# A change to a kernel

A Trainium2 kernel in raw Bass for eight cores. Each change is traced through the code before it is run; then its result is given, and at the end why.

## The inputs

From the reference program:

~~~python
kernel_name = 'mk_prb_d1_jaxref_1024_09bb2d'
def setup_inputs(seed: int = 0):
    np.random.seed(seed)
    _w = jnp.asarray
    def _L0_attn_setup():
        import jax, jax.numpy as jnp
        from jax import lax
        import numpy as np
        import math
        EMBED_DIM = 1024
        NUM_HEADS = 16
        REDUCTION = 2
        key = jax.random.key(seed)
        ks = jax.random.split(key, 11)
        B, N, C = (2, 4096, EMBED_DIM)
        s = 1.0 / math.sqrt(C)
        return {'x': jax.random.normal(ks[0], (B, N, C), jnp.float32), 'q_w': jax.random.normal(ks[1], (C, C), jnp.float32) * s, 'q_b': jax.random.normal(ks[2], (C,), jnp.float32) * s, 'k_w': jax.random.normal(ks[3], (C, C), jnp.float32) * s, 'k_b': jax.random.normal(ks[4], (C,), jnp.float32) * s, 'v_w': jax.random.normal(ks[5], (C, C), jnp.float32) * s, 'v_b': jax.random.normal(ks[6], (C,), jnp.float32) * s, 'conv_w': jax.random.normal(ks[7], (C, 1, 3), jnp.float32) * 0.5, 'conv_b': jax.random.normal(ks[8], (C,), jnp.float32) * 0.1, 'out_w': jax.random.normal(ks[9], (C, C), jnp.float32) * s, 'out_b': jax.random.normal(ks[10], (C,), jnp.float32) * s}
    _L0_attn_in = _L0_attn_setup()
    def _L0_ffn_setup():
        import jax, jax.numpy as jnp
        import numpy as np
        H = 1024
        I = 4096
        E = 4
        LN_EPS = 1e-12
        def _layer_norm(x, gamma, beta, eps=LN_EPS):
            mu = jnp.mean(x, axis=-1, keepdims=True)
            var = jnp.mean(jnp.square(x - mu), axis=-1, keepdims=True)
            return (x - mu) * jax.lax.rsqrt(var + eps) * gamma + beta
        key = jax.random.key(seed)
        ks = jax.random.split(key, 8)
        B, S = (4, 512)
        scale = 0.02
        return {'hidden_states': jax.random.normal(ks[0], (B, S, H), jnp.float32), 'W_router': jax.random.normal(ks[1], (H, E), jnp.float32) * scale, 'W1': jax.random.normal(ks[2], (E, H, I), jnp.float32) * scale, 'b1': jax.random.normal(ks[3], (E, I), jnp.float32) * scale, 'Wo': jax.random.normal(ks[4], (I, H), jnp.float32) * scale, 'bo': jax.random.normal(ks[5], (H,), jnp.float32) * scale, 'ln_gamma': jnp.ones((H,), jnp.float32), 'ln_beta': jnp.zeros((H,), jnp.float32)}
    _L0_ffn_in = _L0_ffn_setup()
    _d = {
        "L0_attn_x": _L0_attn_in["x"],
        "L0_attn_q_w": _L0_attn_in["q_w"],
        "L0_attn_q_b": _L0_attn_in["q_b"],
        "L0_attn_k_w": _L0_attn_in["k_w"],
        "L0_attn_k_b": _L0_attn_in["k_b"],
        "L0_attn_v_w": _L0_attn_in["v_w"],
        "L0_attn_v_b": _L0_attn_in["v_b"],
        "L0_attn_conv_w": _L0_attn_in["conv_w"],
        "L0_attn_conv_b": _L0_attn_in["conv_b"],
        "L0_attn_out_w": _L0_attn_in["out_w"],
        "L0_attn_out_b": _L0_attn_in["out_b"],
        "L0_ffn_W_router": _L0_ffn_in["W_router"],
        "L0_ffn_W1": _L0_ffn_in["W1"],
        "L0_ffn_b1": _L0_ffn_in["b1"],
        "L0_ffn_Wo": _L0_ffn_in["Wo"],
        "L0_ffn_bo": _L0_ffn_in["bo"],
        "L0_ffn_ln_gamma": _L0_ffn_in["ln_gamma"],
        "L0_ffn_ln_beta": _L0_ffn_in["ln_beta"],
    }
    _x0 = _d["L0_attn_x"]
    _d["L0_attn_x"] = jax.random.normal(jax.random.fold_in(jax.random.key(seed), 1), (16, 2048, 1024), dtype=_x0.dtype)
    del _x0
    return _d
~~~

## The kernel

This version passes the check below. Parts that the changes do not touch are left out, as marked.

~~~python
import numpy as np
import contextlib
import concourse.bass as bass
import concourse.mybir as mybir
from concourse.bass_utils import run_bass_kernel_spmd
F32 = mybir.dt.float32
BF16 = mybir.dt.bfloat16
I32 = mybir.dt.int32
U8 = mybir.dt.uint8
AF = mybir.ActivationFunctionType
ALU = mybir.AluOpType
AX = mybir.AxisListType
N_CORES = 8
D = 1024
CC = 8
NE = 4
NIS = 8
# ... lines 18 to 27 left out
class Emitter:
    def __init__(self):
        self.ops = {e: [] for e in ENGS}
    def emit(self, eng, fn, waits=(), incs=()):
        ws = tuple((s, v) for (s, v) in waits if v and v > 0)
# ... lines 33 to 35 left out
    def run(self, eng_name, eng):
        for fn, waits, incs in self.ops[eng_name]:
            for s, v in waits:
# ... lines 39 to 70 left out
        np.asarray(inputs["L0_attn_v_b"], np.float32),
    ], axis=0))
    d["eye"] = np.eye(128, dtype=np.float32)
    d["tri"] = f(np.triu(np.ones((128, 128), np.float32), 1))
    return d
# ... lines 76 to 81 stand in the diff
    NKC = KEYS // 128
    NQB = seq // 512
    NTOK = nb * seq
    TILE = 256
    NJ = (NTOK + NE * (TILE - 1)) // TILE
    NSL = NJ * (TILE // 128)
    NW1SLOT = 6
    NPAIR = NQB * HP
    nc = bass.Bass("TRN2", target_bir_lowering=False)
    def din(name, shape, dt=F32):
        return nc.dram_tensor(name, shape, dt, kind="ExternalInput").ap()
    def dint(name, shape, dt):
        return nc.dram_tensor(name, shape, dt, kind="Internal").ap()
    x_d = din("x", [NTOK, D])
    out_d = nc.dram_tensor("out", [NTOK, D], F32, kind="ExternalOutput").ap()
    qwT_d, kwT_d, vwT_d, owT_d = [din(n, [128, CC * D]) for n in ("qwT", "kwT", "vwT", "owT")]
# ... lines 98 to 101 left out
    b1_d = din("b1", [NE * 128, 32])
    wo_d = din("wo", [NIS, 128, 4 * D])
    rows_d = din("rows", [5, D])
    tri_d, eye_d = din("tri", [128, 128]), din("eye", [128, 128])
    scrW1 = dint("scrW1", [NE * NIS * 128, CC * 512], BF16)
# ... lines 107 to 120 stand in the diff
    sXNB = [mksem(f"sXNB{i}") for i in range(2)]
    sSTL = [mksem(f"sSTL{i}") for i in range(3)]
    sSTS = [mksem(f"sSTS{i}") for i in range(3)]
    sW1 = [mksem(f"sW1_{i}") for i in range(6)]
    sWo = [mksem(f"sWo{i}") for i in range(NIS)]
    sB1 = [mksem(f"sB1_{i}") for i in range(2)]
    sXB = [mksem(f"sXB{i}") for i in range(3)]
    sXG = [mksem(f"sXG{i}") for i in range(2)]
    sXA = [mksem(f"sXA{i}") for i in range(2)]
    sYO = [mksem(f"sYO{i}") for i in range(2)]
    sT, sSC, sV, sG = mksem("sT"), mksem("sSC"), mksem("sV"), mksem("sG")
    own = {"tensor": sT, "scalar": sSC, "vector": sV, "gpsimd": sG}
    E = Emitter()
    K = Tok()
    def op(eng, fn, waits=(), inc=True):
        E.emit(eng, fn, waits=list(waits), incs=[(own[eng], 1)] if inc else [])
        return (own[eng], own[eng].n)
    def dma(eng, fn, sem, waits=()):
        E.emit(eng, fn, waits=list(waits), incs=[(sem, 16)])
        return (sem, sem.n)
# ... lines 141 to 147 left out
    perm = sb("perm", [128, NSL], I32)
# ... lines 149 to 159 left out
    def place(name, shape, dt, off):
        with contextlib.ExitStack() as c:
            if off:
                c.enter_context(nc.sbuf_tensor("pad_" + name, [128, off], U8))
            return c.enter_context(nc.sbuf_tensor(name, shape, dt))
    def bank(name, shape, dt, at):
        with contextlib.ExitStack() as c:
            if at:
                c.enter_context(nc.psum_tensor("pad_" + name, [128, at * 512], F32))
            return c.enter_context(nc.psum_tensor(name, shape, dt))
    KB = 1024
    O_QT, O_KT, O_V, O_OW, O_QW, O_VW, O_KW, O_ROWS = [k * KB for k in (0, 32, 48, 64, 80, 96, 112, 128)]
    O_XNT = 144 * KB
# ... lines 173 to 176 left out
    O_STG = O_RC + 2 * KB
# ... lines 178 to 180 left out
    ow = place("ow", [128, CC * D], BF16, O_OW)
    qw = place("qw", [128, CC * D], BF16, O_QW)
    vw = place("vw", [128, CC * D], BF16, O_VW)
    kw = place("kw", [128, CC * D], BF16, O_KW)
    wrb = place("wrb", [128, NE, D], F32, O_KW)
    row = [place(f"row{i}", [128, D], F32, O_ROWS + i * 4 * KB) for i in range(4)]
    xnT = [place(f"xnT{i}", [128, CC, 520], BF16, O_XNT + i * 8320) for i in range(2)]
# ... lines 188 to 193 left out
    otp = [place(f"otp{i}", [128, HP, 512], BF16, O_OTP + i * 8 * KB) for i in range(2)]
    rc = place("rc", [128, 512], F32, O_RC)
    stg = [place(f"stg{i}", [128, D], F32, O_STG + i * 4 * KB) for i in range(3)]
    ps_s = [bank(f"ps_s{i}", [128, 1024], F32, 2 * i) for i in range(2)]
    ps_q = [bank(f"ps_q{i}", [128, 512], F32, i) for i in range(4)]
    ps_a = [bank(f"ps_a{i}", [128, 512], F32, 4 + 2 * i) for i in range(2)]
    ps_m = [bank(f"ps_m{i}", [128, 512], F32, 5 + 2 * i) for i in range(2)]
    ps_t = {i: bank(f"ps_t{i}", [128, CC, 128], BF16, i) for i in (5, 7)}
    m_const = None
    for dst, src in [(eye_bf, eye_d), (qb_sb, qb_d), (kb_sb, kb_d), (convw_sb, convw_d), (convb_sb, convb_d)]:
        m_const = dma("gpsimd", lambda g, d_=dst, s_=src: g.dma_start(d_[:, :], s_[:, :]), sCONST)
    op("vector", lambda v: v.memset(mhalf[:, :], -0.5))
# ... lines 206 to 213 stand in the diff
    q_last, kv_last, conv_last = {}, {}, {}
    def a_load(gt):
        s_ = ring["n"] % 4
        ring["n"] += 1
        m = dma("sync", lambda s, s_=s_: s.dma_start(row[s_][:, :], x_d[gt * 128:(gt + 1) * 128, :]),
                sX[s_], ring["free"][s_])
        tile_in[gt] = [s_, m]
    def a_stats(gt):
        s_, m = tile_in[gt]
        for h in range(2):
            m2 = op("vector", lambda v, h_=h: v.bn_stats(
                lst[:, s_, 6 * h_:6 * h_ + 6], row[s_][:, h_ * 512:(h_ + 1) * 512]), [m])
        m = op("vector", lambda v: v.bn_aggr(lmv[:, s_, :], lst[:, s_, :]), [m2])
        m = op("vector", lambda v: v.tensor_scalar(
            lrs[:, s_, 0:1], lmv[:, s_, 1:2], LN1_EPS, None, op0=ALU.add), [m])
        m = op("gpsimd", lambda g: g.tensor_tensor(
            lrs[:, s_, 1:2], lrs[:, s_, 0:1], mhalf[:, 0:1], op=ALU.pow), [m])
        tile_in[gt].append(m)
    def a_norm(gt):
        s_, _, m = tile_in[gt]
        x2 = gt % 2
        m = op("vector", lambda v: v.tensor_scalar(
            lrs[:, s_, 2:3], lmv[:, s_, 0:1], lrs[:, s_, 1:2], -1.0, op0=ALU.mult, op1=ALU.mult), [m])
        m1 = op("scalar", lambda s: s.activation(
            row[s_][:, :], row[s_][:, :], AF.Identity, bias=lrs[:, s_, 2:3], scale=lrs[:, s_, 1:2]), [m])
        xn_at[gt] = dma("sync", lambda s: s.dma_start(xn_d[gt * 128:(gt + 1) * 128, :], row[s_][:, :]),
                        sXN[s_], [m1])
        m2 = op("scalar", lambda s: s.copy(xnb[x2][:, :], row[s_][:, :]), [m1] + ring["xnb"][x2])
        xnb_at[gt] = dma("sync", lambda s: s.dma_start(xnb_d[gt * 128:(gt + 1) * 128, :], xnb[x2][:, :]),
                         sXNB[x2], [m2])
        ring["free"][s_] = [xn_at[gt], m2]
        tile_in[gt].append(m2)
    def a_transpose(gt, at):
        b, t = divmod(gt, NT)
        blk, q = t // 4, t % 4
        x2, dst = gt % 2, xnT[(t // 4) % 2]
        gb = b * NQB + blk
        m2 = tile_in[gt][3]
        for cc in range(CC):
            m = op("tensor", lambda t_, c=cc: t_.transpose(
                ps_t[at][:, c, :], xnb[x2][:, c * 128:(c + 1) * 128], eye_bf[:, :]),
                ([m2, m_const] + K.bank[at]) if cc == 0 else [], inc=cc == CC - 1)
        ring["xnb"][x2] = [m, xnb_at[gt]]
        w = [m]
        if gb >= 2:
# ... lines 259 to 274 stand in the diff
    def acc_bank():
        r = qr[0] % 4
        qr[0] += 1
        return r
    xd_free = [[], []]
    conv_m = {}
    def conv(b, blk, cc):
        x = xnT[blk % 2]
        i = cc % 2
# ... lines 284 to 290 stand in the diff
        m = op("vector", lambda v: v.scalar_tensor_tensor(
            ctmp[2 * i + 1][:, :], x[:, cc, 8:519:2], convw_sb[:, 3 * cc + 1:3 * cc + 2], ctmp[2 * i][:, :],
            op0=ALU.mult, op1=ALU.add), [m])
        conv_m[gb] = op("vector", lambda v: v.scalar_tensor_tensor(
            xd[blk % 2][:, cc, :], x[:, cc, 9:520:2], convw_sb[:, 3 * cc + 2:3 * cc + 3], ctmp[2 * i + 1][:, :],
            op0=ALU.mult, op1=ALU.add), [m])
    def q_group(b, blk, oc):
        gb = b * NQB + blk
        r = acc_bank()
        for cc in range(CC):
            m = op("tensor", lambda t, c=cc: t.matmul(
                ps_q[r][:, :], qw[:, c * D + oc * 128:c * D + (oc + 1) * 128], xnT[blk % 2][:, c, 8:520],
                start=(c == 0), stop=(c == CC - 1)),
                ([W["q"], xnt_at[gb]] + K.bank[r]) if cc == 0 else [], inc=cc == CC - 1)
        q_last[gb] = m
        w = [m, m_const] + ([s_last[(b - 1, blk)]] if b else [])
        qev[(b, blk)] = op("scalar", lambda s: s.activation(
            qT[:, blk, oc, :], ps_q[r][:, :], AF.Identity, bias=qb_sb[:, oc:oc + 1]), w)
        K.bank[r] = [qev[(b, blk)]]
    def k_group(b, blk, oc):
        gb = b * NQB + blk
        r = acc_bank()
        for cc in range(CC):
            m = op("tensor", lambda t, c=cc: t.matmul(
                ps_q[r][:, 0:256], kw[:, c * D + oc * 128:c * D + (oc + 1) * 128], xd[blk % 2][:, c, :],
                start=(c == 0), stop=(c == CC - 1)),
                ([W["k"], conv_m[gb]] + K.bank[r]) if cc == 0 else [], inc=cc == CC - 1)
        kv_last["k", gb] = m
        w = [m, m_const] + ([s_last[(b - 1, NQB - 1)]] if b else [])
        kev[(b, blk)] = op("scalar", lambda s: s.activation(
            kT[:, oc, blk * 256:(blk + 1) * 256], ps_q[r][:, 0:256], AF.Identity, bias=kb_sb[:, oc:oc + 1]), w)
        K.bank[r] = [kev[(b, blk)]]
    def v_group(b, blk, kt, oh):
        gb = b * NQB + blk
        r = acc_bank()
        for cc in range(CC):
            m = op("tensor", lambda t, c=cc: t.matmul(
                ps_q[r][:, :], xd[blk % 2][:, c, kt * 128:(kt + 1) * 128],
                vw[:, c * D + oh * 512:c * D + (oh + 1) * 512], start=(c == 0), stop=(c == CC - 1)),
                ([W["v"], conv_m[gb]] + K.bank[r]) if cc == 0 else [], inc=cc == CC - 1)
        kv_last["v", gb] = m
        xd_free[blk % 2] = [m]
        w = [m, W["vb"]] + ([pv_last[b - 1]] if b else [])
        vev[(b, blk)] = op("vector", lambda v: v.tensor_tensor(
# ... lines 335 to 376 stand in the diff
                    accum_out=lg[:, t_ * NE + e_:t_ * NE + e_ + 1]), [m, W["wr"], q_last[(b + 1) * NQB - 1], (sV, sV.n)])
                ring["free"][s_] = [me]
                yield True
        K.router = me
        for e in range(NE):
            dst = masks_all[:, b * NT * NE + e:(b + 1) * NT * NE:NE]
            first = True
            for j in range(NE):
# ... lines 385 to 387 left out
                to = dst if first else mtmp[:, :]
# ... lines 389 to 394 left out
        K.masks = m
    cast = {"n": 0}
    stn = [0]
    stg_free = [[], [], []]
    out_x = {}
    otp_at, op_last = {}, {}
    def load_out_x(gt):
        s_ = stn[0] % 3
        stn[0] += 1
        out_x[gt] = (s_, dma("sync", lambda s: s.dma_start(stg[s_][:, :], x_d[gt * 128:(gt + 1) * 128, :]),
                             sSTL[s_], stg_free[s_]))
    def out_unit(b, qb, u, si):
        tt, oh = divmod(u, 2)
        gt = b * NT + qb * 4 + tt
        for oc in range(CC):
            m = op("tensor", lambda t, o=oc: t.matmul(
                ps_a[si][:, :], otp[qb % 2][:, o, tt * 128:(tt + 1) * 128],
                ow[:, o * D + oh * 512:o * D + (oh + 1) * 512], start=(o == 0), stop=(o == CC - 1)),
                ([otp_at[(b, qb)], W["o"]] + K.bank[4 + 2 * si]) if oc == 0 else [], inc=oc == CC - 1)
        op_last[(b, qb)] = m
        s_, mx = out_x[gt]
        m = op("vector", lambda v: v.tensor_tensor(
            stg[s_][:, oh * 512:(oh + 1) * 512], ps_a[si][:, :], stg[s_][:, oh * 512:(oh + 1) * 512], op=ALU.add),
# ... lines 418 to 432 stand in the diff
            w = [e_at[g - 2]] if g >= 2 else K.bank[2 * (g % 2)] + K.bank[2 * (g % 2) + 1]
            if hp == 0 and kc == 0:
                w = w + [qev[(b, qb)]]
            if g < NKC:
                w = w + [kev[(b, kc // 2)]]
            for h in range(2):
                m = op("tensor", lambda t, h_=h: t.matmul(
                    ps_s[g % 2][:, h_ * 512:(h_ + 1) * 512],
                    kT[64 * h_:64 * (h_ + 1), hp, kc * 128:(kc + 1) * 128],
                    qT[64 * h_:64 * (h_ + 1), qb, hp, :], start=True, stop=True), w if h == 0 else [], inc=h == 1)
# ... lines 443 to 452 left out
        def values(g):
            P, kc = divmod(g, NKC)
# ... lines 455 to 466 left out
            for h in range(2):
                m = op("tensor", lambda t, h_=h: t.matmul(
                    ps_m[si][64 * h_:64 * (h_ + 1), :], ones64[:, :],
                    pbuf[g % 4][:, h_ * 512:(h_ + 1) * 512], start=(kc == 0), stop=(kc == NKC - 1)),
                    inc=h == 1)
# ... lines 472 to 489 left out
        for g in range(NG):
            P, kc = divmod(g, NKC)
            qb, hp = divmod(P, HP)
            if kc == 0 and cast["n"] < NE * NIS and (P % 4 < 3 if b == 0 else P % 2 == 0):
                cast["n"] += 1
                dma("gpsimd", lambda g_, p_=cast["n"] - 1: g_.dma_start(
                    scrW1[p_ * 128:(p_ + 1) * 128, :], w1_d[p_, :, :]), sCAST, [(sT, sT.n)])
            expo(g)
            if g + 2 < NG:
# ... lines 499 to 510 stand in the diff
        at = [O_XNT]
        def rsb(name, shape, dt=F32):
            t = place("rt_" + name, shape, dt, at[0])
            at[0] += (shape[1] * 4 + 31) // 32 * 32
            return t
        tri = rsb("tri", [128, 128])
        onesf = rsb("ones", [128, 128])
        pre = rsb("pre", [128, NM])
        cum = [rsb(f"cum{i}", [128, NM]) for i in range(2)]
        tot = rsb("tot", [128, NM])
        cnt = rsb("cnt", [128, 4 * NE])
# ... lines 522 to 547 stand in the diff
        op("tensor", lambda t: t.matmul(pp[:, 0, :], tri[:, :], masks_all[:, :], start=True, stop=True),
           [m_tri, K.masks, m_fill] + K.bank[a], inc=False)
        m_pt = op("tensor", lambda t: t.matmul(pp[:, 1, :], onesf[:, :], masks_all[:, :], start=True, stop=True))
        dve(lambda v: v.tensor_copy(pre[:, :], pp[:, 0, :]), [m_pt])
        K.bank[a] = [dve(lambda v: v.tensor_copy(tot[:, :], pp[:, 1, :]))]
        dve(lambda v: v.tensor_copy(cum[0][:, :], tot[:, :]))
        yield "sum"
        cur, sh = 0, 1
        while sh < NTT:
# ... lines 557 to 563 left out
        inc = cum[cur]
# ... lines 565 to 583 left out
        K.texp = dve(lambda v: v.tensor_copy(texp[:, :], jf[:, NJ:2 * NJ]))
        yield "texp"
        dve(lambda v: v.tensor_scalar(cnt[:, 3 * NE:4 * NE], cnt[:, 2 * NE:3 * NE], float(TILE), None, op0=ALU.mult))
        dve(lambda v: v.tensor_tensor(pre[:, :], pre[:, :], inc[:, :], op=ALU.add))
        dve(lambda v: v.tensor_tensor(pre[:, :], pre[:, :], tot[:, :], op=ALU.subtract))
        for e in range(NE):
            dve(lambda v, e_=e: v.tensor_scalar(
                pre[:, e_:NM:NE], pre[:, e_:NM:NE], cnt[:, 3 * NE + e_:3 * NE + e_ + 1], None, op0=ALU.add))
        dve(lambda v: v.tensor_tensor(pre[:, :], pre[:, :], masks_all[:, :], op=ALU.mult))
        dve(lambda v: v.tensor_reduce(posf[:, 0:NTT], pre.rearrange("p (t e) -> p t e", e=NE), axis=AX.X, op=ALU.add))
        yield "slot"
        dve(lambda v: v.tensor_copy(posi[:, 0:NTT], posf[:, 0:NTT]))
        dve(lambda v: v.tensor_scalar(posi[:, NTT:2 * NTT], posi[:, 0:NTT], 7, None, op0=ALU.arith_shift_right))
# ... lines 597 to 611 stand in the diff
    xb = place("ff_xb", [128, 3, 2, D], BF16, O_ROWS)
    xg = place("ff_xg", [128, 2, CC, TILE], BF16, O_XNT)
    it = place("ff_it", [128, 3, 4, TILE], BF16, O_XNT + 8 * KB)
    yb = place("ff_yb", [128, 2, 2, D], F32, O_OW)
    xr = place("ff_xr", [128, 2, 2, D], F32, O_OTP)
    xa = place("ff_xa", [128, 2, D], F32, O_P)
    gam, bet, bo = [place("ff_" + n, [128, D], F32, O_STG + i * 4 * KB) for i, n in enumerate(("gam", "bet", "bo"))]
    pu = [bank(f"ff_pu{i}", [128, 2, TILE], F32, i) for i in range(3)]
    ptr = bank("ff_pt", [128, CC, 128], BF16, 3)
    py = bank("ff_py", [128, 4, 512], F32, 4)
    def row_bc(i):
        return rows_d[i:i + 1, :].broadcast_to([128, D])
    M = {}
    def ffn_rows():
        free = [t for f in stg_free for t in f]
        for dst, i in ((gam, 0), (bet, 1), (bo, 3)):
# ... lines 628 to 630 left out
    u_done, d_done, t_done = {}, {}, {}
    tev, gel, yev, xr_free, xa_free, rs = {}, {}, {}, {}, {}, {}
# ... lines 633 to 636 left out
    def by_expert(s, table, base, rows, step):
# ... lines 638 to 640 left out
        at = s.snap(q, donate=True, min_val=base, max_val=(NE - 1) * step + base)
        view = table[0:rows, :]
        return q, bass.AP(tensor=view.tensor, offset=at, ap=view.ap)
    def dyn_load(s, dst, table, base, step):
        q, src = by_expert(s, table, base, 128, step)
# ... lines 646 to 652 left out
    def load_w1(k):
        j, i = divmod(k, NIS)
        sl = k % NW1SLOT
        if i == 0:
            E.emit("sync", lambda s, j_=j: read_expert(s, j_), waits=[K.texp] if j == 0 else [])
            E.emit("sync", lambda s, j_=j: dyn_load(
                s, b1t[:, j_ % 2, :].bitcast(U8), b1_d.bitcast(U8), 0, 128 * 128),
                waits=[gel[(j - 2, NIS - 1, 1)]] if j >= 2 else [], incs=[(sB1[j % 2], 16)])
            b1_ld[j] = (sB1[j % 2], sB1[j % 2].n)
        E.emit("sync", lambda s, i_=i, sl_=sl: dyn_load(
            s, w1[:, sl_, :].bitcast(U8), scrW1.bitcast(U8), i_ * 128 * CC * 1024, NIS * 128 * CC * 1024),
            waits=[u_done[divmod(k - NW1SLOT, NIS)]] if k >= NW1SLOT else [
                (sCAST, sCAST.n), (q_last[nb * NQB - 1], kv_last["v", nb * NQB - 1], K.router)[k // 2]],
            incs=[(sW1[sl], 16)])
        w1_ld[k] = (sW1[sl], sW1[sl].n)
    def gather_x(j):
        for a in range(2):
            E.emit("gpsimd", lambda g, j_=j, a_=a: g.indirect_dma_start(
                xr[:, j_ % 2, a_, :], None, xn_d[:, :],
                bass.IndirectOffsetOnAxis(perm[:, 2 * j_ + a_:2 * j_ + a_ + 1], 0)),
                waits=[xr_free[(j - 2, a)]] if j >= 2 else [op_last[(nb - 1, NQB - 1)]], incs=[(sXG[j % 2], 16)])
        xr_ld[j] = (sXG[j % 2], sXG[j % 2].n)
    def gather_a(j, a):
        w = [xa_free[(j - 1, a)]] if j >= 1 else [M["bet"]] + [(q, q.n) for q in sSTS]
        E.emit("gpsimd", lambda g, j_=j, a_=a: g.indirect_dma_start(
            xa[:, a_, :], None, xa_d[:, :],
            bass.IndirectOffsetOnAxis(perm[:, 2 * j_ + a_:2 * j_ + a_ + 1], 0)),
            waits=w, incs=[(sXA[a], 16)])
        xa_ld[(j, a)] = (sXA[a], sXA[a].n)
    def gather_b(j):
        for a in range(2):
# ... lines 684 to 690 stand in the diff
        w = w + K.bank[3]
        for cc in range(CC):
            E.emit("tensor", lambda t, j_=j, a_=a, c=cc: t.transpose(
                ptr[:, c, :], xb[:, j_ % 3, a_, c * 128:(c + 1) * 128], eye_bf[:, :]),
                waits=w if cc == 0 else [], incs=[(sT, 1)] if cc == CC - 1 else [])
        t_done[(j, a)] = (sT, sT.n)
        w = [t_done[(j, a)]]
        if j >= 2:
            w.append(u_done[(j - 2, NIS - 1)])
        E.emit("vector", lambda v, j_=j, a_=a: v.tensor_copy(
            xg[:, j_ % 2, :, a_ * 128:(a_ + 1) * 128], ptr[:, :, :]), waits=w, incs=[(sV, 1)])
        tev[(j, a)] = (sV, sV.n)
        K.bank[3] = [tev[(j, a)]]
    def up(j, i):
        k = j * NIS + i
        for h in range(2):
# ... lines 707 to 710 left out
            for q in range(2):
                ic = 2 * h + q
                for cc in range(CC):
                    E.emit("tensor", lambda t, r_=r, q_=q, ic_=ic, c=cc, j_=j, sl=k % NW1SLOT: t.matmul(
                        pu[r_][:, q_, :], w1[:, sl, c * 512 + ic_ * 128:c * 512 + (ic_ + 1) * 128],
                        xg[:, j_ % 2, c, :], start=(c == 0), stop=(c == CC - 1)),
                        waits=w if (q == 0 and cc == 0) else [],
                        incs=[(sT, 1)] if (q == 1 and cc == CC - 1) else [])
            m = (sT, sT.n)
            u_done[(j, i)] = m
            for q in range(2):
# ... lines 722 to 727 left out
                E.emit("scalar", lambda s, r_=r, q_=q, ic_=ic, i_=i, j_=j, k_=k: s.activation(
                    it[:, k_ % 3, ic_, :], pu[r_][:, q_, :], AF.Gelu,
                    bias=b1t[:, j_ % 2, i_ * 4 + ic_:i_ * 4 + ic_ + 1]),
                    waits=w, incs=[(sSC, 1)] if q == 1 else [])
# ... lines 732 to 735 left out
    def down(j, i):
        k = j * NIS + i
        for a in range(2):
            for oh in range(2):
                for ic in range(4):
                    w = []
                    if a == 0 and oh == 0 and ic == 0:
                        w = [gel[(j, i, 1)]]
                        if j == 0:
                            w.append(wo_ld[i])
                    if i == 0 and ic == 0:
                        w = w + ([yev[(j - 1, a, oh)]] if j else K.bank[4 + 2 * a + oh])
                    E.emit("tensor", lambda t, a_=a, o=oh, ic_=ic, i_=i, k_=k: t.matmul(
                        py[:, 2 * a_ + o, :], it[:, k_ % 3, ic_, a_ * 128:(a_ + 1) * 128],
                        wo[:, i_, ic_ * D + o * 512:ic_ * D + (o + 1) * 512],
                        start=(i_ == 0 and ic_ == 0), stop=(i_ == NIS - 1 and ic_ == 3)),
                        waits=w, incs=[(sT, 1)] if (a == 1 and oh == 1 and ic == 3) else [])
        d_done[(j, i)] = (sT, sT.n)
    def finish(j):
        p = j % 2
        def v1(fn, waits=()):
            E.emit("vector", fn, waits=waits, incs=[(sV, 1)])
# ... lines 758 to 766 left out
        for a in range(2):
# ... lines 768 to 776 left out
            E.emit("gpsimd", lambda g, a_=a: g.tensor_tensor(
                rsd[:, 2 + a_:3 + a_], rsd[:, a_:a_ + 1], mhalf[:, a_:a_ + 1], op=ALU.pow),
                waits=[m], incs=[(sG, 1)])
            rs[a] = (sG, sG.n)
        for a in range(2):
# ... lines 782 to 788 left out
            E.emit("gpsimd", lambda g, y_=y, j_=j, a_=a: g.indirect_dma_start(
                out_d[:, :], bass.IndirectOffsetOnAxis(perm[:, 2 * j_ + a_:2 * j_ + a_ + 1], 0), y_, None,
                bounds_check=NTOK - 1, oob_is_err=False), waits=[m], incs=[(sYO[p], 16)])
# ... lines 792 to 797 left out
    def load_wo(i):
        w = s_last[(nb - 1, 2 if i < 3 else 3)] if i < 6 else pv_last[nb - 1]
        wo_ld[i] = dma("gpsimd", lambda g: g.dma_start(wo[:, i, :], wo_d[i, :, :]), sWo[i], [w])
    def ffn(tail):
        for a in range(2):
            transpose_x(0, a)
# ... lines 804 to 813 stand in the diff
                        gather_b(3)
                        for j_ in range(2):
                            gather_x(j_)
                            gather_a(0, j_)
# ... lines 818 to 824 stand in the diff
                if i == 6 and j + 4 < NJ:
# ... lines 826 to 841 stand in the diff
        if P >= NPAIR - 4:
            gt = NT + P - (NPAIR - 4)
            if kc == 1:
                a_stats(gt)
            elif kc == 4:
# ... lines 847 to 863 stand in the diff
                M["rt"] = True
                for j in range(3):
                    gather_b(j)
                for i in range(3):
                    if P >= 3 * HP:
                        load_wo(i)
        elif "rt" in M and "w1" not in M and P >= 3 * HP:
            M["w1"] = True
# ... lines 872 to 878 left out
    E.emit("sync", None, waits=[(sYO[0], sYO[0].n), (sYO[1], sYO[1].n)])
# ... lines 880 to 905 left out
~~~

## The check

Each version is built for the chip and then run in the instruction-level simulator with its race detector on. The run must end, and the outputs must be finite and agree with the reference within bounds. A version can fail by a data race, a semaphore race, a deadlock, NaN or inf, wrong values, a read of memory that it has not written, or a refusal by the build. The simulator fills memory that was never written with NaN and refuses most reads of bytes that still belong to an earlier tile.

## Change 1, to the kernel above

~~~diff
--- before.py
+++ after.py
@@ -76,6 +76,7 @@
 class Tok:
     def __init__(self):
         self.bank = {i: [] for i in range(8)}
+        self.store = []
 def build_nc(seq=2048, nb=2, debug=False):
     NT = seq // 128
     KEYS = seq // 2
@@ -107,14 +108,12 @@
     xn_d = dint("xn_d", [NTOK + 128, D], F32)
     xnb_d = dint("xnb_d", [NTOK + 128, D], BF16)
     xa_d = dint("xa_d", [NTOK + 128, D], F32)
-    perm_d = dint("perm_d", [NSL * 128, 1], I32)
     st = contextlib.ExitStack()
     def sb(name, shape, dt):
         return st.enter_context(nc.sbuf_tensor(name, shape, dt))
     def mksem(name):
         return Sem(st.enter_context(nc.semaphore(name)), name)
-    sCONST, sCAST, sROW, sPERM = [mksem(n) for n in ("sCONST", "sCAST", "sROW", "sPERM")]
-    sRT, sRT2, sRT3 = [mksem(n) for n in ("sRT", "sRT2", "sRT3")]
+    sCONST, sCAST, sROW, sRT, sRT2 = [mksem(n) for n in ("sCONST", "sCAST", "sROW", "sRT", "sRT2")]
     sWQ, sWK, sWV, sWO, sWR, sVB = [mksem(n) for n in ("sWQ", "sWK", "sWV", "sWO", "sWR", "sVB")]
     sX = [mksem(f"sX{i}") for i in range(4)]
     sXN = [mksem(f"sXN{i}") for i in range(4)]
@@ -206,8 +205,7 @@
     m_ones = op("vector", lambda v: v.memset(ones64[:, :], 1.0))
     def load_w(dst, src, sem, waits=()):
         return dma("gpsimd", lambda g: g.dma_start(dst[:, :], src[:, :]), sem, waits)
-    W = {"q": load_w(qw, qwT_d, sWQ), "k": load_w(kw, kwT_d, sWK),
-         "v": load_w(vw, vwT_d, sWV), "o": load_w(ow, owT_d, sWO)}
+    W = {}
     ring = {"n": 0, "free": [[], [], [], []], "xnb": [[], []]}
     tile_in = {}
     xn_at, xnb_at, xnt_at = {}, {}, {}
@@ -259,16 +257,8 @@
             w.append(q_last[gb - 2])
         me = op("vector", lambda v: v.tensor_copy(dst[:, :, 8 + q * 128:8 + (q + 1) * 128], ps_t[at][:, :, :]), w)
         K.bank[at] = [me]
-        if q == 0 and blk == 0:
-            op("vector", lambda v: v.memset(dst[:, :, 7:8], 0.0), w)
         if q == 3:
             xnt_at[gb] = me
-            if blk < NQB - 1:
-                w = [me]
-                if gb >= 1:
-                    w.append(q_last[gb - 1])
-                op("vector", lambda v: v.tensor_copy(
-                    xnT[(blk + 1) % 2][:, :, 7:8], dst[:, :, 519:520]), w)
     qev, kev, vev = {}, {}, {}
     s_last, pv_last = {}, {}
     qr = [0]
@@ -284,7 +274,13 @@
         gb = b * NQB + blk
         w = [xnt_at[gb], m_const]
         if cc == 0:
+            if blk == 0:
+                conv_m["edge", gb] = op("vector", lambda v: v.memset(x[:, :, 7:8], 0.0), w)
+            else:
+                conv_m["edge", gb] = op("vector", lambda v: v.tensor_copy(
+                    x[:, :, 7:8], xnT[(blk - 1) % 2][:, :, 519:520]), w)
             w = w + xd_free[blk % 2] + ([pv_last[b - 1]] if b else [])
+        w.append(conv_m["edge", gb])
         m = op("vector", lambda v: v.tensor_scalar(
             ctmp[2 * i][:, :], x[:, cc, 7:518:2], convw_sb[:, 3 * cc:3 * cc + 1], convb_sb[:, cc:cc + 1],
             op0=ALU.mult, op1=ALU.add), w)
@@ -335,42 +331,37 @@
             v_sb[:, 2 * blk + kt, oh * 512:(oh + 1) * 512], ps_q[r][:, :],
             vb_bc[:, oh * 512:(oh + 1) * 512], op=ALU.add), w)
         K.bank[r] = [vev[(b, blk)]]
-    def project(b, tail):
+    def project(b, order, todo):
         W["vb"] = dma("sync", lambda s: s.dma_start(vb_bc[:, :], rows_d[4:5, :].broadcast_to([128, D])), sVB,
                       [pv_last[b - 1]] if b else [])
-        for blk in range(NQB):
-            nxt = [b * NT + 4 * (blk + 1) + t for t in range(4)] if blk + 1 < NQB else []
-            todo = {}
-            def at(g, fn):
-                todo.setdefault(g, []).append(fn)
-            for c in range(CC):
-                at(c, lambda c_=c: conv(b, blk, c_))
-            for t, gt in enumerate(nxt):
-                at((0, 1, 2, 3)[t], lambda g_=gt: a_load(g_))
-                at((2, 6, 9, 11)[t], lambda g_=gt: a_stats(g_))
-                at((6, 9, 13, 15)[t], lambda g_=gt: a_norm(g_))
-                at((8, 12, 16, 18)[t], lambda g_=gt, t_=t: a_transpose(g_, (5, 7)[t_ % 2]))
-            if blk == 0:
-                for u, fn in enumerate(tail):
-                    at(1 + u, fn)
-            groups = [lambda o=oc: q_group(b, blk, o) for oc in range(CC)]
-            groups += [lambda o=oc: k_group(b, blk, o) for oc in range(CC)]
-            groups += [lambda k=kt, o=oh: v_group(b, blk, k, o) for kt in range(2) for oh in range(2)]
-            for g, grp in enumerate(groups):
-                for fn in todo.get(g, []):
+        for kind, blk in order:
+            for i in range(4 if kind == "v" else 8):
+                for fn in todo.get((kind, blk, i), []):
                     fn()
-                grp()
+                if kind == "q":
+                    q_group(b, blk, i)
+                elif kind == "k":
+                    k_group(b, blk, i)
+                else:
+                    v_group(b, blk, i // 2, i % 2)
         for e in range(NE):
             W["wr"] = dma("sync", lambda s, e_=e: s.dma_start(
                 wrb[:, e_, :], wr_d[e_:e_ + 1, :].broadcast_to([128, D])), sWR,
                 [kv_last["k", b * NQB + NQB - 1]])
     def router(b):
-        for t in range(NT):
-            gt = b * NT + t
+        got = {}
+        def fetch(t):
             s_ = ring["n"] % 4
             ring["n"] += 1
-            m = dma("sync", lambda s, s_=s_, g_=gt: s.dma_start(row[s_][:, :], xn_d[g_ * 128:(g_ + 1) * 128, :]),
-                    sX[s_], ring["free"][s_] + [xn_at[gt]])
+            gt = b * NT + t
+            got[t] = (s_, dma("sync", lambda s: s.dma_start(row[s_][:, :], xn_d[gt * 128:(gt + 1) * 128, :]),
+                              sX[s_], ring["free"][s_] + [xn_at[gt]]))
+        for t in range(3):
+            fetch(t)
+        for t in range(NT):
+            if t + 3 < NT:
+                fetch(t + 3)
+            s_, m = got[t]
             for e in range(NE):
                 me = op("vector", lambda v, s_=s_, e_=e, t_=t: v.scalar_tensor_tensor(
                     dump[:, :], row[s_][:, :], 1.0, wrb[:, e_, :], op0=ALU.mult, op1=ALU.mult,
@@ -418,15 +409,19 @@
             [m, mx])
         K.bank[4 + 2 * si] = [m]
         if oh == 1:
-            st_ = dma("sync", lambda s: s.dma_start(xa_d[gt * 128:(gt + 1) * 128, :], stg[s_][:, :]), sSTS[s_], [m])
-            stg_free[s_] = [st_]
-            if gt + 2 < (b + 1) * NT:
-                load_out_x(gt + 2)
+            K.store.append((b, gt, s_, m))
+    def flush_stores():
+        for b, gt, s_, m in K.store:
+            stg_free[s_] = [dma("sync", lambda s, g_=gt, s_=s_: s.dma_start(
+                xa_d[g_ * 128:(g_ + 1) * 128, :], stg[s_][:, :]), sSTS[s_], [m])]
+            if gt + 3 < (b + 1) * NT:
+                load_out_x(gt + 3)
+        K.store = []
     def attention(b, side):
         NG = NPAIR * NKC
         s_at, e_at, pv_at = {}, {}, {}
-        load_out_x(b * NT)
-        load_out_x(b * NT + 1)
+        for t in range(3):
+            load_out_x(b * NT + t)
         def scores(g):
             P, kc = divmod(g, NKC)
             qb, hp = divmod(P, HP)
@@ -499,12 +494,18 @@
                 scores(g + 2)
             if kc == 5 and qb >= 1:
                 out_unit(b, qb - 1, hp, (P + 1) % 2)
+            if kc == 1:
+                flush_stores()
             side(P, kc)
             values(g)
         for i in range(4):
             K.bank[i] = [e_at[NG - 1]]
     def out_tail(b):
-        return [lambda u_=u: out_unit(b, NQB - 1, u_, u_ % 2) for u in range(2 * 4)]
+        def unit(u):
+            out_unit(b, NQB - 1, u, u % 2)
+            if u % 2 == 0 or u == 7:
+                flush_stores()
+        return [lambda u_=u: unit(u_) for u in range(2 * 4)]
     def route():
         NTT = nb * NT
         NM = NTT * NE
@@ -522,26 +523,31 @@
         cnti = rsb("cnti", [128, NE], I32)
         posf = rsb("posf", [128, 4 * NTT])
         posi = rsb("posi", [128, 2 * NTT], I32)
-        tok = rsb("tok", [128, NTT], I32)
-        fill = rsb("fill", [128, NSL], I32)
+        ioti = rsb("ioti", [128, 128], I32)
+        iota = rsb("iota", [128, 128])
+        tokc = rsb("tokc", [128, 2])
+        slot = rsb("slot", [128, 3 * NSL])
         jio = rsb("jio", [1, NJ], I32)
         jf = rsb("jf", [1, 3 * NJ])
         zero = place("rt_zero", [128, D], F32, O_XNT + 12416)
+        ohl = place("rt_ohl", [128, NTT, 128], BF16, O_ROWS)
+        ohr = place("rt_ohr", [128, NTT, 3, NSL], BF16, O_ROWS + 8 * KB)
         def dve(fn, waits=()):
             return op("vector", fn, list(waits) + [(sV, sV.n)])
         m0 = q_last[nb * NQB - 1]
         m_tri = dma("sync", lambda s: s.dma_start(tri[:, :], tri_d[:, :]), sRT, [m0, (sV, sV.n)])
-        m_tok = op("gpsimd", lambda g: g.iota(tok[:, :], [[128, NTT]], base=0, channel_multiplier=1),
-                   [m0, (sV, sV.n)])
+        m_io = op("gpsimd", lambda g: g.iota(ioti[:, :], [[1, 128]], base=0, channel_multiplier=0),
+                  [m0, (sV, sV.n)])
         m_jio = op("gpsimd", lambda g: g.iota(jio[:, :], [[1, NJ]], base=0, channel_multiplier=0))
+        m_pio = op("gpsimd", lambda g: g.iota(posi[:, 0:1], [[1, 1]], base=0, channel_multiplier=1))
         dve(lambda v: v.memset(onesf[:, :], 1.0), [m0])
-        dve(lambda v: v.memset(fill[:, :], NTOK))
+        dve(lambda v: v.tensor_copy(iota[:, :], ioti[:, :]), [m_io])
+        dve(lambda v: v.tensor_copy(tokc[:, 0:1], posi[:, 0:1]), [m_pio])
         m_fill = dve(lambda v: v.memset(zero[:, :], 0.0))
-        for dst, src in [(perm_d.rearrange("(p t) o -> p (t o)", p=128), fill[:, :]),
-                         (xn_d[NTOK:NTOK + 128, :], zero[:, :]),
+        for dst, src in [(xn_d[NTOK:NTOK + 128, :], zero[:, :]),
                          (xa_d[NTOK:NTOK + 128, :], zero[:, :]),
                          (xnb_d[NTOK:NTOK + 128, :], zero[:, 0:D // 2].bitcast(BF16))]:
-            m_filled = dma("sync", lambda s, d_=dst, s_=src: s.dma_start(d_, s_), sRT2, [m_fill])
+            K.pads = dma("sync", lambda s, d_=dst, s_=src: s.dma_start(d_, s_), sRT2, [m_fill])
         yield "prep"
         a = K.at
         pp = bank("rt_ps", [128, 2, NM], F32, a)
@@ -597,15 +603,38 @@
         dve(lambda v: v.tensor_copy(posf[:, NTT:2 * NTT], posi[:, NTT:2 * NTT]))
         dve(lambda v: v.tensor_scalar(posf[:, 2 * NTT:3 * NTT], posf[:, NTT:2 * NTT], -128.0, None, op0=ALU.mult))
         dve(lambda v: v.tensor_tensor(posf[:, 2 * NTT:3 * NTT], posf[:, 2 * NTT:3 * NTT], posf[:, 0:NTT], op=ALU.add))
-        dve(lambda v: v.tensor_scalar(posf[:, 2 * NTT:3 * NTT], posf[:, 2 * NTT:3 * NTT], float(NSL), None, op0=ALU.mult))
-        dve(lambda v: v.tensor_tensor(posf[:, 2 * NTT:3 * NTT], posf[:, 2 * NTT:3 * NTT], posf[:, NTT:2 * NTT], op=ALU.add))
-        m_adr = dve(lambda v: v.tensor_copy(posi[:, 0:NTT], posf[:, 2 * NTT:3 * NTT]))
+        lo, hi = posf[:, 2 * NTT:3 * NTT], posf[:, NTT:2 * NTT]
+        def over(ap, n, m):
+            return ap.rearrange("p (t o) -> p t o", o=1).broadcast_to([128, n, m])
+        def under(ap, n, m):
+            return ap.rearrange("p (o t) -> p o t", o=1).broadcast_to([128, n, m])
+        yield "slot"
+        H = NTT // 2
+        dve(lambda v: v.tensor_tensor(
+            ohr[:, :, 2, :], over(hi, NTT, NSL), under(iota[:, 0:NSL], NTT, NSL), op=ALU.is_equal), [K.router])
+        dve(lambda v: v.tensor_scalar(ohr[:, :, 1, :], ohr[:, :, 2, :], tokc[:, 0:1], None, op0=ALU.mult))
+        yield "right"
+        dve(lambda v: v.tensor_tensor(
+            ohr[:, :, 0, :], ohr[:, :, 2, :], over(iota[:, 0:NTT], NTT, NSL), op=ALU.mult))
+        dve(lambda v: v.tensor_tensor(
+            ohl[:, 0:H, :], over(lo[:, 0:H], H, 128), under(iota[:, :], H, 128), op=ALU.is_equal))
+        yield "left"
+        m_oh = dve(lambda v: v.tensor_tensor(
+            ohl[:, H:NTT, :], over(lo[:, H:NTT], H, 128), under(iota[:, :], H, 128), op=ALU.is_equal))
+        yield "left"
+        a = K.at
+        pq = bank("rt_pq", [128, 3 * NSL], F32, a)
         for t in range(NTT):
-            m = dma("gpsimd", lambda g, t_=t: g.indirect_dma_start(
-                perm_d[:, :], bass.IndirectOffsetOnAxis(posi[:, t_:t_ + 1], 0), tok[:, t_:t_ + 1], None),
-                sRT3, [m_adr, m_tok, m_filled] if t == 0 else [])
-        K.perm = dma("gpsimd", lambda g: g.dma_start(
-            perm[:, :], perm_d.rearrange("(p t) o -> p (t o)", p=128)), sPERM, [m])
+            m = op("tensor", lambda t_, k=t: t_.matmul(
+                pq[:, :], ohl[:, k, :], ohr[:, k, :, :].rearrange("p a s -> p (a s)"),
+                start=(k == 0), stop=(k == NTT - 1)), [m_oh] + K.bank[a] if t == 0 else [], inc=t == NTT - 1)
+        K.bank[a] = [dve(lambda v: v.tensor_copy(slot[:, :], pq[:, :]), [m])]
+        dve(lambda v: v.scalar_tensor_tensor(
+            slot[:, 0:NSL], slot[:, 0:NSL], 128.0, slot[:, NSL:2 * NSL], op0=ALU.mult, op1=ALU.add))
+        dve(lambda v: v.tensor_scalar(
+            slot[:, 2 * NSL:3 * NSL], slot[:, 2 * NSL:3 * NSL], -float(NTOK), float(NTOK), op0=ALU.mult, op1=ALU.add))
+        dve(lambda v: v.tensor_tensor(slot[:, 0:NSL], slot[:, 0:NSL], slot[:, 2 * NSL:3 * NSL], op=ALU.add))
+        K.perm = dve(lambda v: v.tensor_copy(perm[:, :], slot[:, 0:NSL]))
         yield "perm"
     wo = place("ff_wo", [128, NIS, 4 * D], BF16, O_QT)
     w1 = place("ff_w1", [128, NW1SLOT, CC * 512], BF16, O_QW)
@@ -684,7 +713,7 @@
             E.emit("gpsimd", lambda g, j_=j, a_=a: g.indirect_dma_start(
                 xb[:, j_ % 3, a_, :], None, xnb_d[:, :],
                 bass.IndirectOffsetOnAxis(perm[:, 2 * j_ + a_:2 * j_ + a_ + 1], 0)),
-                waits=[t_done[(j - 3, a)]] if j >= 3 else [K.perm, K.router] + [(q, q.n) for q in sXNB + sXN], incs=[(sXB[j % 3], 16)])
+                waits=[t_done[(j - 3, a)]] if j >= 3 else [K.perm, K.pads] + [(q, q.n) for q in sXNB + sXN], incs=[(sXB[j % 3], 16)])
         xb_ld[j] = (sXB[j % 3], sXB[j % 3].n)
     def transpose_x(j, a):
         w = [xb_ld[j]]
@@ -804,10 +833,10 @@
         for j in range(NJ):
             for i in range(NIS):
                 up(j, i)
-                if j == 0 and i < 2:
-                    for fn in tail[4 * i:4 * i + 4]:
+                if j == 0 and i < 3:
+                    for fn in tail[3 * i:3 * i + 3]:
                         fn()
-                    if i == 1:
+                    if i == 2:
                         ffn_rows()
                         for i_ in range(3, NIS):
                             load_wo(i_)
@@ -818,7 +847,10 @@
                 if i == 0 and j >= 1:
                     down(j - 1, NIS - 1)
                     finish(j - 1)
-                elif i >= 1:
+                elif i == 2 and j == 0:
+                    down(0, 0)
+                    down(0, 1)
+                elif i >= 2 or i >= 1 and j >= 1:
                     down(j, i - 1)
                 if i in (4, 6) and j + 1 < NJ:
                     transpose_x(j + 1, (i - 4) // 2)
@@ -826,16 +858,48 @@
                     gather_b(j + 4)
         down(NJ - 1, NIS - 1)
         finish(NJ - 1)
+    def later(todo, at, fn):
+        todo.setdefault(at, []).append(fn)
     for t in range(4):
         a_load(t)
-    for t in range(4):
+    W["q"] = load_w(qw, qwT_d, sWQ)
+    for t in range(6):
         a_stats(t)
         a_norm(t)
-        a_transpose(t, (5, 7)[t % 2])
-    project(0, [])
+        if t < 4:
+            a_transpose(t, (5, 7)[t % 2])
+            a_load(t + 4)
+    W["k"] = load_w(kw, kwT_d, sWK, [W["q"]])
+    todo = {}
+    for t in range(2):
+        later(todo, ("q", 0, t), lambda t_=t: a_stats(6 + t_))
+    for blk, tr, nrm in ((1, (("q", 0, 1), ("q", 0, 3), ("q", 0, 5), ("q", 0, 7)), None),
+                         (2, (("k", 1, 0), ("k", 1, 3), ("k", 1, 6), ("v", 1, 1)), (("k", 0, 2), ("k", 0, 4))),
+                         (3, (("k", 2, 1), ("k", 2, 4), ("k", 2, 7), ("v", 2, 1)), (("q", 2, 2), ("q", 2, 5)))):
+        for t in range(2):
+            if nrm:
+                later(todo, nrm[t], lambda g_=4 * blk + t: a_norm(g_))
+        for t in range(4):
+            later(todo, tr[t], lambda g_=4 * blk + t, t_=t: a_transpose(g_, (5, 7)[t_ % 2]))
+            if t < 2:
+                later(todo, tr[t], lambda g_=4 * blk + t + 2: a_norm(g_))
+    for t in range(4):
+        later(todo, ("q", 1, t), lambda t_=t: a_load(8 + t_))
+        later(todo, ("q", 1, 4 + t), lambda t_=t: a_stats(8 + t_))
+        later(todo, ("k", 1, (1, 2, 4, 6)[t]), lambda t_=t: a_load(12 + t_))
+        later(todo, (("q", 2, 0), ("q", 2, 3), ("q", 2, 6), ("k", 2, 0))[t], lambda t_=t: a_stats(12 + t_))
+    for c in range(CC):
+        for blk, at in ((0, ("q", 0, c)), (1, ("k", 0, c)), (2, ("q", 2, c)), (3, ("q", 3, c))):
+            later(todo, at, lambda b_=blk, c_=c: conv(0, b_, c_))
+    def next_w(name, dst, src, sem, after):
+        W[name] = load_w(dst, src, sem, [W[after]])
+    later(todo, ("q", 1, 0), lambda: next_w("v", vw, vwT_d, sWV, "k"))
+    later(todo, ("k", 1, 0), lambda: next_w("o", ow, owT_d, sWO, "v"))
+    project(0, [("q", 0), ("q", 1), ("k", 0), ("v", 0), ("k", 1), ("v", 1),
+                ("q", 2), ("k", 2), ("v", 2), ("q", 3), ("k", 3), ("v", 3)], todo)
     r0 = router(0)
     def side0(P, kc):
-        if kc in (1, 2, 3) and "k1" not in M and not next(r0, False):
+        if kc in (2, 3, 6) and "k1" not in M and not next(r0, False):
             M["k1"] = W["k"] = load_w(kw, kwT_d, sWK, [K.router])
             for t in range(4):
                 a_load(NT + t)
@@ -847,17 +911,33 @@
                 a_norm(gt)
             elif kc == 6:
                 a_transpose(gt, 5 + 2 * ((P + 1) % 2))
+                a_load(gt + 4)
     attention(0, side0)
-    project(1, out_tail(0))
+    todo = {}
+    for blk in range(NQB):
+        groups = [("q", blk, g) for g in range(8)] + [("k", blk, g) for g in range(8)] + [("v", blk, g) for g in range(4)]
+        for c in range(CC):
+            later(todo, groups[c], lambda b_=blk, c_=c: conv(1, b_, c_))
+        for t in range(4):
+            gt = NT + 4 * (blk + 1) + t
+            if blk < NQB - 1:
+                later(todo, groups[(2, 6, 9, 11)[t]], lambda g_=gt: a_stats(g_))
+                later(todo, groups[(6, 9, 13, 15)[t]], lambda g_=gt: a_norm(g_))
+                later(todo, groups[(8, 12, 16, 18)[t]], lambda g_=gt, t_=t: a_transpose(g_, (5, 7)[t_ % 2]))
+            if blk < NQB - 2:
+                later(todo, groups[(8, 12, 16, 18)[t]], lambda g_=gt: a_load(g_ + 4))
+    for u, fn in enumerate(out_tail(0)):
+        later(todo, ("q", 0, u + 1) if u < 7 else ("k", 0, 0), fn)
+    project(1, [(k, blk) for blk in range(NQB) for k in "qkv"], todo)
     r1, rt = router(1), route()
     def side1(P, kc):
         K.at = 5 + 2 * ((P + 1) % 2)
         if P == 0 and kc == 2:
             next(rt)
-        elif kc in (1, 2, 3, 4) and "r1" not in M:
+        elif kc in (2, 3, 6) and "r1" not in M:
             if not next(r1, False):
                 M["r1"] = True
-        elif "r1" in M and "rt" not in M and (kc == 6 or "rs" in M and kc in (1, 2, 3)):
+        elif "r1" in M and "rt" not in M and (kc == 6 or "rs" in M and kc in (2, 3, 4)):
             M["rs"] = True
             step = next(rt)
             if step == "perm":
~~~

### Trace

1. Hunks in order.
- `Tok.store` list is added.
- `perm_d`, `sPERM` and `sRT3` are dropped.
- The four weight loads leave the head, and `W = {}` starts empty.
- The column 7 memset and copy leave `a_transpose` and enter `conv` at cc == 0.
- `project` takes an order and a todo table.
- `router` prefetches three tiles into the 4-slot `row` ring.
- Output stores are deferred through `K.store`, and `x` loads go three ahead in the 3-slot `stg`.
- `route` builds `perm` from one-hots (`ohl`, `ohr` at O_ROWS) and 32 matmuls into bank `K.at`.
- `gather_b` waits on `K.pads` in place of `K.router`.
- `ffn` spreads the tail over i = 0..2 and delays `down(0,0)`.
- The prologue, `side0`, the batch 1 schedule and `side1` are rewritten.

2. Prologue ring. `a_load` 0..3 fills slots 0..3. The loop then normalises t and calls `a_load(t + 4)` into slot t, whose `ring["free"]` was just set to `[xn_at, m2]`. Does `a_stats(4)` overwrite `lrs` slot 0 while gpsimd or scalar still reads it? Its first op waits for the load, which waited for m2, which follows the pow and the activation of tile 0. `a_norm(4)` writes `xnb[0]`, last used by tile 2, whose transpose came at t = 2. Closed.

3. Batch 0 tiles. At ("q",0,0) stats 6 run; at ("q",0,1) come stats 7, transpose 4, norm 6; at q3 transpose 5 and norm 7; at q5 and q7 transposes 6 and 7. `tile_in[gt][3]` exists each time, and `xnt_at[1]` is set before ("q",1). Loads 8..11 at ("q",1,0..3) find tiles 4..7 normalised. Norms 8 and 9 at ("k",0,2) and ("k",0,4) follow transposes 6 and 7. Transposes 8 and 9 at ("k",1,0) and ("k",1,3) each precede norms 10 and 11. Loads 12..15 at ("k",1,1/2/4/6) follow norms 8, 9, 10 (k1,0) and 11 (k1,3). Stats 13 at ("q",2,3) precede norm 13 at ("q",2,5); stats 15 at ("k",2,0) precede norm 15 at ("k",2,4). No key is missing.

4. Column 7. Block 1's edge copy runs at ("k",0,0) and reads `xnT[0]` column 519. Could block 2 have replaced it? Transpose 8 is first issued at ("k",1,0), and by then the vector queue has waited for this copy: block 1's conv ops at ("k",0,c) wait `conv_m["edge", gb]`. That transpose also waits `q_last[0]`. Block 2's edge at ("q",2,0) reads `xnT[1]`, rewritten from ("k",2,1); block 3's at ("q",3,0) reads `xnT[0]`, not rewritten then. The read-after-write has an explicit wait: `w.append(conv_m["edge", gb])` is attached to every cc. `q_group` reads only 8:520. In batch 1 the edge of blk comes at group 0 and the overwriting transposes at group 8 onward.

5. `xd`. `conv(0,1)` at ("k",0,c) writes `xd[1]`, unused before. `conv(0,2)` at ("q",2,0) waits `xd_free[0]`, set by the last v group of block 0, which follows the k groups on the tensor queue. `conv(0,3)` waits on block 1 likewise. `conv_m[1]` is complete before ("k",1).

6. Weights. "k" waits "q" and is loaded after the prologue; "v" is loaded at ("q",1,0), ahead of ("v",0); "o" at ("k",1,0), ahead of attention. Could gpsimd, held at these waits, block the pow for ever? The awaited DMAs are already issued and need nothing later. Every token names an instruction emitted earlier, so no cycle forms.

7. Router. The first call fetches 0, 1, 2, then 3; four slots. At t = 1 it fetches 4 into slot 0, freed by tile 0's `me`. At t = 12 it fetches 15; later trips fetch none. Each fetch waits `xn_at[gt]`. One DMA per `sX` slot is in flight. Batch 0 needs 69 calls at three per P, ending at P = 22 kc 6, before P = 28. At P = 28..31 norm is at kc 4 and `a_load(gt + 4)` at kc 6, so the slot is freed first. In batch 1 loads at groups 8, 12, 16, 18 follow norms at 6, 9, 13, 15.

8. Stores. Unit hp = 7 at P = 31 leaves gt 11 pending. Tail u = 0 uses gt 12, loaded when 9 was flushed, then flushes 11 and loads 14. u = 2 flushes 12 and loads 15; u = 4 flushes 13, u = 6 flushes 14, u = 7 flushes 15. Load gt + 3 reuses the slot just stored and waits that store. Batch 1 starts at stn = 16, slots 1, 2, 0, all flushed. In `ffn` all eight tail units precede `ffn_rows` at i = 2, so `stg_free` and `sSTS` counts are final there.

9. Space in `route`. NTT = 32, NJ = 5116 // 256 = 19, NSL = 38. `ohl` takes 32·128·2 = 8192 bytes and `ohr` 32·3·38·2 = 7296, ending at 15488 of the 16384 of `row`. The `rsb` tiles sum to 3072 + 64 + 32 + 512 + 256 + 512 + 512 + 32 + 480 + 96 + 256 = 5824 bytes, below `xnT[1]` at 8320 and `zero` at 12416. The places of `dump` and `mtmp` are left out. `pq` is 114 fp32, 456 bytes, one bank.

10. Ownership of O_ROWS. The first `ohr` write waits `K.router`, whose `me` ops waited for every refetch of every slot. `gather_b` later overwrites the region with `xb`; it waits `K.perm`, which follows the copy of `pq`, which waits the last matmul. So the dropped explicit `K.router` is covered by `K.perm`, a later value of `sV`.

11. Arithmetic. Position = 128·hi + lo. Section 2 holds the hi one-hot, section 1 times p, section 0 times t; all at most 127, exact in bf16. The product with the lo one-hot gives at [lo, hi] the values t, p and 1. Then t·128 + p − 4096 + 4096 is the token, and an empty slot gives 4096, the pad row. The old address lo·38 + hi read as "(p t)" also gave perm[lo, hi]. The group starts at k = 0 and stops at k = 31 in one bank, nothing else open there.

12. Operands. Zero-step views lie in the free dimensions, rows start at partition 0, `pq` is read alone from PSUM, and gpsimd touches only SBUF. `tokc` waits `m_pio`; `iota` waits `m_io`; `posi` column 0 is rewritten later by vector after that copy.

13. Bank of `pq`. `a = K.at` is read on resumption, the bank opposite to P's `ps_m`. The steps moved from kc 1..3 to 2..4, and the matmul waits `K.bank[a]`. The lines that set that token after normalisation are left out; the move is to later kc. Steps start at P = 23 kc 6 and go four per P, so `perm` is ready at P = 26 kc 3, before P = 31.

14. Pads. `K.pads` is the third `sRT2` increment, 48, the full count as the Trainium skill's DMA page demands. `gather_x` and `gather_a` follow the waiting `gather_b` on gpsimd. `it`, overlapping `zero`, is written only after gathered data passed that wait.

15. `down`. `it` has three slots; k = 0, 1, 2 fill them before `down(0,0)` and `down(0,1)` at i = 2, and `up(0,3)` comes after `d_done[(0,0)]` exists. `py` banks 4 and 6 take `K.bank` tokens after tail unit 7. `wo` 0..2 are loaded earlier.

16. No fault was found. The riskiest new access is the one-hot data laid over `row` and then under `xb`, closed by `[K.router]` on the first write and `K.perm` at `gather_b`. Residual doubt sits in the unseen `dump` placement and bank bookkeeping. The forecast is a pass.

Verdict before the run: it passes the check (chance of passing: 86 in 100).

### Result

The version passed the check. It also gave the right result on a Trainium2 chip.

## Why change 1 passed

A near version failed with a data race:

~~~text
RaceCondition: Single-core race (core 0)
WRITE(xnb0) without proper synchronization with prior op READ(xnb0) that updates sXNB0 to 48, but this WRITE only waited on sXNB0 >= 32. The prior op is SDMA packets on HWDGE queue of SP (qSPDynamicHW) engines 0,1,2,3,4,5,6,7,8,9,10,11,12,13,14,15 (#17 on engine 0).
Prior Instruction I-81 :  SP DMACopy out=[dt.bfloat16@xnb_d_set+524288:[[1024, 128], [1, 1024]]] in=[dt.bfloat16@xnb0_set:[[1024, 128], [1, 1024]]] queue=qSPDynamicHW mode=Copy oob_is_err=True cce_op=AluOpType.bypass single_packet=False ant_dge_precooked=True  update:S[sXNB0]+=16
[cut]
~~~

From that version to this one (the hunks that bear on the fault; 2 others are left out):

~~~diff
--- before.py
+++ after.py
@@ -866,5 +864,5 @@
         a_load(t)
     W["q"] = load_w(qw, qwT_d, sWQ)
-    for t in range(8):
+    for t in range(6):
         a_stats(t)
         a_norm(t)
@@ -874,16 +872,21 @@
     W["k"] = load_w(kw, kwT_d, sWK, [W["q"]])
     todo = {}
+    for t in range(2):
+        later(todo, ("q", 0, t), lambda t_=t: a_stats(6 + t_))
+    for blk, tr, nrm in ((1, (("q", 0, 1), ("q", 0, 3), ("q", 0, 5), ("q", 0, 7)), None),
+                         (2, (("k", 1, 0), ("k", 1, 3), ("k", 1, 6), ("v", 1, 1)), (("k", 0, 2), ("k", 0, 4))),
+                         (3, (("k", 2, 1), ("k", 2, 4), ("k", 2, 7), ("v", 2, 1)), (("q", 2, 2), ("q", 2, 5)))):
+        for t in range(2):
+            if nrm:
+                later(todo, nrm[t], lambda g_=4 * blk + t: a_norm(g_))
+        for t in range(4):
+            later(todo, tr[t], lambda g_=4 * blk + t, t_=t: a_transpose(g_, (5, 7)[t_ % 2]))
+            if t < 2:
+                later(todo, tr[t], lambda g_=4 * blk + t + 2: a_norm(g_))
     for t in range(4):
-        later(todo, ("q", 0, 2 * t + 1), lambda t_=t: a_transpose(4 + t_, (5, 7)[t_ % 2]))
         later(todo, ("q", 1, t), lambda t_=t: a_load(8 + t_))
         later(todo, ("q", 1, 4 + t), lambda t_=t: a_stats(8 + t_))
-        later(todo, ("k", 0, 2 * t), lambda t_=t: a_norm(8 + t_))
-        later(todo, (("k", 1, 0), ("k", 1, 3), ("k", 1, 6), ("v", 1, 1))[t],
-              lambda t_=t: a_transpose(8 + t_, (5, 7)[t_ % 2]))
-        later(todo, ("k", 1, 2 * t), lambda t_=t: a_load(12 + t_))
-        later(todo, ("q", 2, 2 * t), lambda t_=t: a_stats(12 + t_))
-        later(todo, ("q", 2, 2 * t + 1), lambda t_=t: a_norm(12 + t_))
-        later(todo, (("k", 2, 1), ("k", 2, 4), ("k", 2, 7), ("v", 2, 1))[t],
-              lambda t_=t: a_transpose(12 + t_, (5, 7)[t_ % 2]))
+        later(todo, ("k", 1, (1, 2, 4, 6)[t]), lambda t_=t: a_load(12 + t_))
+        later(todo, (("q", 2, 0), ("q", 2, 3), ("q", 2, 6), ("k", 2, 0))[t], lambda t_=t: a_stats(12 + t_))
     for c in range(CC):
         for blk, at in ((0, ("q", 0, c)), (1, ("k", 0, c)), (2, ("q", 2, c)), (3, ("q", 3, c))):
~~~

The easiest break was reuse of the two `xnb` buffers. `a_norm(gt)` waits `ring["xnb"][x2]`, and only `a_transpose` refreshes that list, with `[m, xnb_at[gt]]`. The rule comes from this code: between two norms of one parity, the transpose of the earlier tile must be emitted.

The near version ran `for t in range(8)` with transposes only for t < 4. Norm 6 therefore used the token left by transpose 2, sXNB0 >= 32. The store of tile 4 raises sXNB0 to 48, and its offset in the message, 524288 = 4·128·1024, is tile 4's. The cut message does not print the writing instruction; it is likely norm 6's `s.copy(xnb[x2]...)`. Its later norms 10 and 11, emitted ahead of transposes 8 and 9, had the same flaw (not run).

Here the loop stops at 6. At `("q", 0, 1)` `a_transpose(4)` is appended before `a_norm(6)`, and in each of blocks 1 to 3 the norm of tile t + 2 shares the key of transpose t, for t = 0 and 1, and is appended after it. Norm 6 thus waits both transpose 4 and sXNB0 >= 48.

The edge move closes another hole. The old copy at transpose 7, key `("q", 0, 7)`, would have put block 1's column 519 into `xnT[0]` column 7 before `conv(0, 0, 7)` read it, probably giving wrong values (not run). The copy now sits in `conv`.

The trace in hindsight. The forecast was right. Step 3 decided it: "Transposes 8 and 9 at ("k",1,0) and ("k",1,3) each precede norms 10 and 11", with transpose 4 ahead of norm 6. It closed on missing keys, however, and did not quote the `ring["xnb"]` token that makes this order necessary; step 2 traced that buffer only as far as tile 4. Step 16 ranked the one-hot overlay as riskiest, while the neighbouring failure lay in `xnb`. Recounts of 15488 bytes, 5824 bytes and the store sequence agree. Steps 9 and 13 rested partly on left-out lines, the places of `dump` and `mtmp` and the `K.bank` updates after normalisation; the simulator pass settles these for the simulator, and the correct chip result is one observation.

To carry over. When a software pipeline is rescheduled, check for each double buffer which call refreshes its free-token list, and that this call is emitted between every two writers of the same buffer. Also check that carried edge columns are not overwritten before their last reader.
